# A change to a kernel

A Trainium2 kernel in raw Bass. Each change is traced through the code before it is run; then its result is given, and at the end why.

## The inputs

From the reference program:

~~~python
kernel_name = 'mk_flamingo_gated_d1_seqx_r8_4f330a'
~~~

The reference program's inputs, by name, type and shape:

~~~text
x: float32 [4, 256, 256]
ctx_1024: float32 [4, 64, 128]
mask_BxS2_bf1: bool [4, 64]
g_xattn: float32 [1]
g_ffn: float32 [1]
L0_xattn_Wq: float32 [256, 2048]
L0_xattn_Wk: float32 [128, 1024]
L0_xattn_Wv: float32 [128, 1024]
L0_xattn_Wo: float32 [2048, 256]
L0_ffn_gate_w: float32 [4, 256]
L0_ffn_w1: float32 [4, 512, 256]
L0_ffn_w3: float32 [4, 512, 256]
L0_ffn_w2: float32 [4, 256, 512]
L0_ffn_sw1: float32 [256, 256]
L0_ffn_sw3: float32 [256, 256]
L0_ffn_sw2: float32 [256, 256]
~~~

## The kernel

This version passes the check below. Parts that the changes do not touch are left out, as marked.

~~~python
import math
from contextlib import ExitStack
import concourse.bass as bass
from concourse import mybir
F32 = mybir.dt.float32
F32R = mybir.dt.float32r
BF16 = mybir.dt.bfloat16
I32 = mybir.dt.int32
U32 = mybir.dt.uint32
U8 = mybir.dt.uint8
ALU = mybir.AluOpType
ACT = mybir.ActivationFunctionType
AX = mybir.AxisListType
P = 128
NB, T, D = 4, 256, 256
S, DV = 64, 128
NH, NG, HD = 16, 8, 128
KD = D // P
NT = NB * T // P
TPB = T // P
NE, H, HS = 4, 512, 256
JE, JS = H // P, HS // P
NM = JS + NE * JE
SW = NH * S
KVQ = 2 * HD + 2 * D
UPC = 2 * KD * P
FFC = UPC + D
REG = 2 * SW * KD
NBLK = 2 * NT + NE - 1
NJ = NT
NCOL = NE * NJ + NE - 1
RS = 4
SCALE = float(HD) ** -0.5
EPS = 1e-5
MASKED = 1e30
HALVES = [(0, 4), (4, 8)]
GROUPS = [(0, 4), (4, 8)]
FIRST = (2 * 4 * P - NE * (P - 1) + P - 1) // P
def wait(eng, sem, n):
    if isinstance(n, int) and n <= 0:
        return
    eng.wait_ge(sem, n)
def build(nc, x, ctxT_kv0, mask, gates, kvq, wo, gwT, ffn, ident_c, before_c, out):
    with ExitStack() as ctx:
        def sb(name, shape, dt=F32):
            return ctx.enter_context(nc.sbuf_tensor(name, shape, dt))
        def sem(name):
            return ctx.enter_context(nc.semaphore(name))
        reg = sb("reg", [P, 2 * NB * REG], F32R)
        reg_at = nc.sbuf_base - 2 * NB * REG * 4
        def over(name, at, shape, dt):
            return nc.alloc_sbuf_tensor_at(name, shape, dt, offset=reg_at + at * 4)
        x_sb = sb("x_sb", [P, NT * D])
        xT_hi = sb("xT_hi", [P, KD, NT * P], F32R)
        xT_lo = sb("xT_lo", [P, KD, NT * P], F32R)
        PT_hi = sb("PT_hi", [P, NG, P], F32R)
        PT_lo = sb("PT_lo", [P, NG, P], F32R)
        w_hi = sb("w_hi", [P, JS, FFC], F32R)
        w_lo = sb("w_lo", [P, JS, FFC], F32R)
# ... lines 60 to 64 left out
        before = sb("before", [P, NE * NE])
# ... lines 66 to 72 left out
        tg = sb("tg", [P, 2])
# ... lines 74 to 139 left out
        WE = JE * FFC
# ... lines 141 to 144 left out
        sT = [over("sT_first", SP3, [P, 2, JS, 4 * P], F32R), over("sT_rest", SP2 + 2048, [P, 2, JS, 4 * P], F32R)]
# ... lines 146 to 152 left out
        s_hid = hid_f
# ... lines 154 to 157 left out
        VT = probs[:, 1, 0:2 * NB * S].rearrange("p (s n) -> p s n", s=2)
# ... lines 159 to 164 left out
        x2d = nc.dram_tensor("x2d", (NT * P, D), F32, kind="Internal").ap()
        bankP, bankQ, bankR, bankS = [ctx.enter_context(nc.psum_tensor(f"bank{c}", [P, 2, 512], F32)) for c in "PQRS"]
        scores_ps = [bankP, bankQ]
        up_ps = [bankP, bankQ]
        su_ps = [(bankP[:, 0, :], bankP[:, 1, :]), (bankQ[:, 0, :], bankR[:, 0, :])]
        turn_ps = bankS[:, 0, :]
        y_acc = bankS[:, 1, 0:D]
        sd_ps = [bankQ[:, 1, 0:D], y_acc]
        x2t_ps = [bankS[:, int(n == NT - 2), 0:D] for n in range(NT)]
        pv_acc = [{NT - 3: bankP[:, 0, 0:D], NT - 2: bankP[:, 1, 0:D]}.get(n, y_acc) for n in range(NT)]
        route_ps = [bankQ[:, 1, :], bankR[:, 1, :]]
# ... lines 176 to 198 left out
        pv_ps, x1_ok, st2, mv2_ok = sem("pv_ps"), sem("x1_ok"), sem("st2"), sem("mv2_ok")
# ... lines 200 to 206 left out
        lists, route, spot_ok, sel_ok, comb_ok, wpart = sem("lists"), sem("route"), sem("spot_ok"), sem("sel_ok"), sem("comb_ok"), sem("wpart")
        selw_ok, tok_ps, wgt_ps, settled, list_ok = sem("selw_ok"), sem("tok_ps"), sem("wgt_ps"), sem("settled"), sem("list_ok")
        tokt_ok, wgt_ok, tok_ok = sem("tokt_ok"), sem("wgt_ok"), sem("tok_ok")
        s_up, s_silu, s_gate, s_hi, s_lo, s_dn = [sem(n) for n in ("s_up", "s_silu", "s_gate", "s_hi", "s_lo", "s_dn")]
        xf_ok, base_st = sem("xf_ok"), sem("base_st")
        gx_ld = [sem(f"gx_ld{i}") for i in range(4)]
        g_ps, g_hi, g_lo = sem("g_ps"), sem("g_hi"), sem("g_lo")
        u_ps, h_silu, h_gate, h_ps, h_hi, h_lo, y_ps, y_ok, y_add = [sem(n) for n in (
            "u_ps", "h_silu", "h_gate", "h_ps", "h_hi", "h_lo", "y_ps", "y_ok", "y_add")]
        def split3(eng, acc, l_hi, l_lo, r_hi, r_lo, start, stop, **kw):
            eng.matmul(acc, l_hi, r_hi, start=start, stop=False, **kw)
            eng.matmul(acc, l_hi, r_lo, start=False, stop=False, **kw)
            return eng.matmul(acc, l_lo, r_hi, start=False, stop=stop, **kw)
        def by_head(ap):
            return ap.rearrange("p (h s) -> p h s", s=S)
        def xtile(n):
            return x_sb[:, bass.ds(n * D, D)]
        def cols(n):
            return slice(n * P, (n + 1) * P)
        block = ctx.enter_context(nc.Block())
        @block.sync
        def _(sp):
# ... lines 229 to 235 left out
            def load_ffn(m):
                if m >= RS:
                    sp.wait_ge(wf_lo, m - RS + 1)
                s = (m + 2) % RS
                sp.dma_start(raw[:, s, :], ffn[m]).then_inc(ffn_ld[s], 16)
            def store_x2(n):
                sp.wait_ge(xn2_ok, n + 1)
                sp.dma_start(x2d[cols(n), :], xn2[:, n % 2, :]).then_inc(x2_st[n % 2], 16)
# ... lines 244 to 275 left out
                load_ffn(2 * n + 7)
            store_x2(6)
            store_x2(7)
            for n in range(NT):
                sp.wait_ge(xf_ok, n + 1)
                sp.dma_start(out[cols(n), :], xtile(n)).then_inc(base_st, 16)
            sp.wait_ge(base_st, 16 * NT)
            sp.wait_ge(y_add, 16 * NBLK)
        @block.tensor
        def _(pe):
            def keys_values(g, s, n):
                if isinstance(g, int) and g == 0:
# ... lines 288 to 356 left out
            def attend(n, q):
                if q == 0:
                    wait(pe, x1_ok, n if n < NT - 3 else NT - 3 if n == NT - 1 else 0)
                    if n == NT - 3:
                        pe.wait_ge(sub_ok, NT - 1)
                pe.wait_ge(pt_lo, n * 2 + q + 1)
                for g in range(q * NG // 2, (q + 1) * NG // 2):
                    mm = split3(pe, pv_acc[n], PT_hi[:, g, :], PT_lo[:, g, :], VO_hi[:, n // TPB, g, :], VO_lo[:, n // TPB, g, :],
                                g == 0, g == NG - 1)
                if q == 1:
                    mm.then_inc(pv_ps, 1)
# ... lines 368 to 374 left out
            def turn_x2(n):
                pe.wait_ge(xn2_ok, n + 1)
                if n == NT - 2:
                    pe.wait_ge(x1_ok, NT)
                else:
                    wait(pe, lg_rd, min(n, NT - 2))
                for k in range(KD):
                    mm = pe.transpose(x2t_ps[n][:, k * P:(k + 1) * P], xn2[:, n % 2, k * P:(k + 1) * P], ident[:, :])
                mm.then_inc(x2_ps, 1)
            def gate_logits(n):
                pe.wait_ge(x2_lo, n + 1)
                for k in range(KD):
                    for i, half in enumerate((xT_hi, xT_lo)):
                        mm = pe.matmul(x2t_ps[n][:, 0:2 * NE], half[:, k, cols(n)], gw[:, k, :], start=k + i == 0, stop=k + i == KD)
                mm.then_inc(lg_ps, 1)
            def shared_up(u, mat):
                hf, j = divmod(u, JS)
                t = slice(hf * 4 * P, (hf + 1) * 4 * P)
                pe.wait_ge(x2_lo, 4 * hf + 4)
                wait(pe, s_gate, u - 1)
                for k in range(KD):
                    c = slice((mat * KD + k) * P, (mat * KD + k + 1) * P)
                    mm = split3(pe, su_ps[j][mat], w_hi[:, j, c], w_lo[:, j, c], xT_hi[:, k, t], xT_lo[:, k, t], k == 0, k == KD - 1)
                mm.then_inc(s_up, 1)
            def shared_down(n):
                hf = n // 4
                pe.wait_ge(s_lo, JS * (hf + 1))
                wait(pe, xf_ok, n - 1)
                if n == 0:
                    pe.wait_ge(settled, 1)
                if n == 1:
                    pe.wait_ge(lg_rd, NT - 1)
                for j in range(JS):
                    mm = split3(pe, sd_ps[n % 2], sT[hf][:, 0, j, cols(n % 4)], sT[hf][:, 1, j, cols(n % 4)],
                                w_hi[:, j, UPC:FFC], w_lo[:, j, UPC:FFC], j == 0, j == JS - 1)
                mm.then_inc(s_dn, 1)
            def places(h):
                t0, t1 = GROUPS[h]
                pe.wait_ge(keep_ok, h + 1)
# ... lines 414 to 426 left out
            def token_table(h):
                pe.wait_ge(sel_ok, h + 1)
                if h == 0:
                    pe.wait_ge(pt_lo, 2 * NT)
                else:
                    pe.wait_ge(wgt_ok, 1)
                for t in range(GROUPS[h][1]):
                    for e in range(NE):
                        mm = pe.matmul(tab_ps[:, e, 0:2, :], spot[:, t * NE + e, :], sel[:, t * NE + e, :, :],
                                       start=t + e == 0, stop=t == GROUPS[h][1] - 1, skip_group_check=True)
                mm.then_inc(tok_ps, 1)
            def weight_table(h):
                pe.wait_ge(selw_ok, h + 1)
                if h == 0:
                    pe.wait_ge(settled, 2)
                else:
                    pe.wait_ge(tokt_ok, 2)
                for t in range(GROUPS[h][1]):
                    for e in range(NE):
                        mm = pe.matmul(tab_ps[:, e, 2:5, :], spot[:, t * NE + e, :], selw[:, t * NE + e, :, :],
                                       start=t + e == 0, stop=t == GROUPS[h][1] - 1, skip_group_check=True)
                mm.then_inc(wgt_ps, 1)
            def turn_block(i):
                pe.wait_ge(gx_ld[i % 4], 16 * (i // 4 + 1))
                if i == 0:
                    pe.wait_ge(lg_rd, NT)
                wait(pe, g_lo, i)
                for k in range(KD):
                    mm = pe.transpose(turn_ps[:, k * P:(k + 1) * P], x_blk[:, i % 4, k * P:(k + 1) * P], ident[:, :])
                mm.then_inc(g_ps, 1)
            def expert_of(i):
                if i in (0, FIRST):
                    pe.wait_ge(list_ok, 1 if i == 0 else 2)
                return pe.value_load(exp_of[0:1, i:i + 1], min_val=0, max_val=NE - 1)
            def up_block(i, e, between):
                pe.wait_ge(g_lo, i + 1)
                wait(pe, h_gate, i - 1)
                if i == 0:
                    pe.wait_ge(s_gate, 2 * JS)
                hi = e_hi[:, bass.ds(e, 1), :].rearrange("p a (j c) -> p (a j) c", c=FFC)
                lo = e_lo[:, bass.ds(e, 1), :].rearrange("p a (j c) -> p (a j) c", c=FFC)
                for mat in range(2):
# ... lines 469 to 475 left out
            def turn_hidden(i):
                pe.wait_ge(h_gate, i + 1)
                wait(pe, h_lo, i)
                for j in range(JE):
                    mm = pe.transpose(hid_ps[:, j * P:(j + 1) * P], hid_f[:, i % 2, j * P:(j + 1) * P], ident[:, :])
                mm.then_inc(h_ps, 1)
            def down_block(i, e):
                pe.wait_ge(h_lo, i + 1)
                wait(pe, y_ok, i)
                hi = e_hi[:, bass.ds(e, 1), :].rearrange("p a (j c) -> p (a j) c", c=FFC)
                lo = e_lo[:, bass.ds(e, 1), :].rearrange("p a (j c) -> p (a j) c", c=FFC)
                for j in range(JE):
                    o = slice(j * P, (j + 1) * P)
                    mm = split3(pe, y_acc, hT_hi[:, i % 2, o], hT_lo[:, i % 2, o], hi[:, j, UPC:FFC], lo[:, j, UPC:FFC],
                                j == 0, j == JE - 1)
                mm.then_inc(y_ps, 1)
# ... lines 492 to 534 left out
            attend(6, 1)
            turn_p(7, 1)
            gate_logits(4)
            attend(7, 0)
            turn_x2(5)
            attend(7, 1)
            pe.wait_ge(wf_lo, JS)
            pe.wait_ge(x1_ok, NT - 1)
            shared_up(0, 0)
            places(0)
            shared_up(0, 1)
            gate_logits(5)
            turn_x2(6)
            pe.wait_ge(pt_lo, 2 * NT)
            shared_up(1, 0)
            turn_x2(7)
            shared_up(1, 1)
            gate_logits(6)
            shared_up(2, 0)
            shared_up(2, 1)
            gate_logits(7)
            shared_down(0)
            shared_down(1)
            token_table(0)
            shared_up(3, 0)
            shared_up(3, 1)
            shared_down(2)
            shared_down(3)
            e = [expert_of(0)]
            shared_down(4)
            shared_down(5)
            shared_down(6)
            turn_block(0)
            shared_down(7)
            pe.wait_ge(wf_lo, NM)
            for i in range(NBLK):
                if i + 1 < NBLK:
                    turn_block(i + 1)
                if i == 1:
                    pe.wait_ge(xf_ok, NT)
                if i == 2:
                    token_table(1)
                up_block(i, e[i], lambda: turn_hidden(i - 1) if i > 0 else None)
                if i == 0:
# ... lines 579 to 582 left out
                    weight_table(0)
                if i > 0:
                    down_block(i - 1, e[i - 1])
                if i == 5:
                    weight_table(1)
            turn_hidden(NBLK - 1)
            down_block(NBLK - 1, e[NBLK - 1])
        @block.scalar
        def _(act):
            def split_wq(g, s, n):
                act.wait_ge(kvq_ld[s], (n + 1) * 16)
                wait(act, a_ps, (g - 1) * 2)
                act.copy(w_hi[:, s, 0:2 * D], raw_kvq[:, s, 2 * HD:KVQ]).then_inc(wq_hi, 1)
            def split_k(g, s):
                act.wait_ge(kv_ps, g + 1)
                act.copy(KT_hi[:, s, :], bankP[:, s, 0:NB * S]).then_inc(k_hi, 1)
# ... lines 599 to 630 left out
            def split_p(n, q):
                act.wait_ge(pt_ps, n * 2 + q + 1)
                act.copy(PT_hi[:, q * NG // 2:(q + 1) * NG // 2, :],
                         bankR[:, q, :].rearrange("p (g n) -> p g n", n=P)).then_inc(pt_hi, 1)
            def normal_x2(n):
                act.wait_ge(mrneg2_ok, n + 1)
                if n >= 2:
                    act.wait_ge(x2_ps, n - 1)
                    act.wait_ge(x2_st[n % 2], 16 * (n // 2))
                act.activation(xn2[:, n % 2, :], xtile(n), ACT.Identity, bias=mrneg2[:, n:n + 1], scale=rstd2[:, n:n + 1]).then_inc(xn2_ok, 1)
            def split_x2(n):
                act.wait_ge(x2_ps, n + 1)
                act.copy(xT_hi[:, :, cols(n)], x2t_ps[n].rearrange("p (k n) -> p k n", k=KD)).then_inc(x2_hi, 1)
            def split_w(m):
                s = (m + 2) % RS
                act.wait_ge(ffn_ld[s], (m // RS + 1) * 16)
                if m < JS:
                    act.wait_ge(a_ps, 2 * NG)
                    to = w_hi[:, m, :]
                else:
                    e, j = divmod(m - JS, JE)
                    act.wait_ge(*((sc_ps, 2 * TPB + e * TPB) if e < NE - 1 else (pv_ps, 2 * TPB)))
                    if e == NE - 2:
                        act.wait_ge(pv_ps, TPB)
                    to = e_hi[:, e, j * FFC:(j + 1) * FFC]
                act.copy(to, raw[:, s, :]).then_inc(wf_hi, 1)
            def raise_e(h):
                t0, t1 = GROUPS[h]
                act.wait_ge(lsub_ok, h + 1)
                act.activation(lexp[:, t0:t1, :], lsub[:, t0:t1, :], ACT.Exp).then_inc(lexp_ok, 1)
            def shared_silu(u):
                act.wait_ge(s_up, 2 * u + 1)
                if u == 0:
                    act.wait_ge(pv_ps, NT)
                wait(act, s_lo, u - 1)
                act.activation(s_hid[:, u % 2, :], su_ps[u % JS][0], ACT.Silu).then_inc(s_silu, 1)
            def shared_split(u):
                act.wait_ge(s_gate, u + 1)
                act.copy(sT[u // JS][:, 0, u % JS, :], s_hid[:, u % 2, :]).then_inc(s_hi, 1)
            def split_block(i):
                act.wait_ge(g_ps, i + 1)
                wait(act, u_ps, 2 * (i - 1))
                act.copy(gT_hi[:, i % 2, :], turn_ps[:, 0:D]).then_inc(g_hi, 1)
            def silu_block(i):
                act.wait_ge(u_ps, 2 * i + 1)
                if i == 0:
                    act.wait_ge(s_lo, 2 * JS)
                wait(act, h_ps, i - 1)
                act.activation(hid_f[:, i % 2, :], up_ps[i % 2][:, 0, :], ACT.Silu).then_inc(h_silu, 1)
            def split_hidden(i):
                act.wait_ge(h_ps, i + 1)
                if i == 0:
                    act.wait_ge(s_dn, NT)
                wait(act, y_ps, i - 1)
                act.copy(hT_hi[:, i % 2, :], hid_ps).then_inc(h_hi, 1)
            def tokens_of(i):
                if i in (0, FIRST):
                    act.wait_ge(list_ok, 1 if i == 0 else 2)
                    act.wait_ge(tokt_ok, 1 if i == 0 else 2)
                c = act.value_load(col[0:1, i:i + 1], min_val=0, max_val=(NE * NJ if i < FIRST else NCOL) - 1)
                act.copy(tok[:, i:i + 1], tok_tab[:, bass.ds(c, 1)]).then_inc(tok_ok, 1)
                return c
            def out_block(i, c):
                act.wait_ge(y_ps, i + 1)
                if i in (0, FIRST):
                    act.wait_ge(wgt_ok, 1 if i == 0 else 2)
                wait(act, y_add, 16 * (i - 3))
                act.activation(y_blk[:, i % 4, :], y_acc, ACT.Copy,
                               scale=(wgt_first if i < FIRST else wgt_tab)[:, bass.ds(c, 1)]).then_inc(y_ok, 1)
# ... lines 700 to 763 left out
            split_x2(5)
            raise_e(0)
            act.activation(warm[:, :], mhalf[:, 0:1], ACT.Silu)
            normal_x2(6)
            shared_silu(0)
            split_w(15)
            split_w(16)
            normal_x2(7)
            split_x2(6)
            shared_split(0)
            split_x2(7)
            shared_silu(1)
            split_w(17)
            shared_split(1)
            shared_silu(2)
            c = [tokens_of(0)]
            shared_split(2)
            shared_silu(3)
            c.append(tokens_of(1))
            shared_split(3)
            for i in range(2, FIRST - 1):
                c.append(tokens_of(i))
            raise_e(1)
            split_block(0)
            c.append(tokens_of(FIRST - 1))
            for i in range(NBLK):
                if i + 1 < NBLK:
                    split_block(i + 1)
                if i > 0:
                    split_hidden(i - 1)
                if i == 0:
                    act.activation(warm[:, :], mhalf[:, 0:1], ACT.Silu)
                if i > 1 and i + FIRST - 1 - (i == 2) < NBLK:
                    c.append(tokens_of(i + FIRST - 1 - (i == 2)))
                silu_block(i)
                if i > 0:
                    out_block(i - 1, c[i - 1])
                if i == 2:
                    c.append(tokens_of(FIRST + 1))
            split_hidden(NBLK - 1)
            out_block(NBLK - 1, c[NBLK - 1])
        @block.vector
        def _(dve):
            def split_kv(g, s):
                dve.wait_ge(k_hi, g + 1)
                dve.tensor_tensor(KT_lo[:, s, :], bankP[:, s, 0:NB * S], KT_hi[:, s, :].bitcast(F32), ALU.subtract)
                wait(dve, vo_ps, (g - 1) * 2)
                dve.tensor_copy(VT[:, s, :], bankP[:, s, NB * S:]).then_inc(kv_sb, 1)
            def evict_query_side(g):
# ... lines 813 to 872 left out
            def split_p(n, q):
                dve.wait_ge(pt_hi, n * 2 + q + 1)
                o = slice(q * NG // 2, (q + 1) * NG // 2)
                dve.tensor_tensor(PT_lo[:, o, :], bankR[:, q, :].rearrange("p (g n) -> p g n", n=P),
                                  PT_hi[:, o, :].bitcast(F32), ALU.subtract).then_inc(pt_lo, 1)
            def add_attention(n):
                dve.wait_ge(pv_ps, n + 1)
                b = n // TPB
                dve.scalar_tensor_tensor(xtile(n), pv_acc[n], tga[:, b:b + 1], xtile(n), ALU.mult, ALU.add).then_inc(x1_ok, 1)
            def statistics(n):
                dve.wait_ge(x1_ok, n + 1)
                dve.bn_stats(stats2[:, n * 6:n * 6 + 6], xtile(n)).then_inc(st2, 1)
            def aggregate(n):
                dve.wait_ge(st2, n + 1)
                dve.bn_aggr(mv2[:, n * 2:n * 2 + 2], stats2[:, n * 6:n * 6 + 6]).then_inc(mv2_ok, 1)
            def split_x2(n):
                dve.wait_ge(x2_hi, n + 1)
                dve.tensor_tensor(xT_lo[:, :, cols(n)], x2t_ps[n].rearrange("p (k n) -> p k n", k=KD),
                                  xT_hi[:, :, cols(n)].bitcast(F32), ALU.subtract).then_inc(x2_lo, 1)
            def read_logits(n):
                dve.wait_ge(lg_ps, n + 1)
                dve.tensor_reduce(logits[:, n, :], x2t_ps[n][:, 0:2 * NE].rearrange("p (i e) -> p e i", i=2), AX.X, ALU.add).then_inc(lg_rd, 1)
            def shared_gate(u):
                dve.wait_ge(s_silu, u + 1)
                dve.wait_ge(s_up, 2 * u + 2)
                dve.tensor_tensor(s_hid[:, u % 2, :], su_ps[u % JS][1], s_hid[:, u % 2, :], ALU.mult).then_inc(s_gate, 1)
            def shared_split(u):
                dve.wait_ge(s_hi, u + 1)
                dve.tensor_tensor(sT[u // JS][:, 1, u % JS, :], s_hid[:, u % 2, :],
                                  sT[u // JS][:, 0, u % JS, :].bitcast(F32), ALU.subtract).then_inc(s_lo, 1)
            def add_shared(n):
                dve.wait_ge(s_dn, n + 1)
                dve.scalar_tensor_tensor(xtile(n), sd_ps[n % 2], tg[:, 1:2], xtile(n), ALU.mult, ALU.add).then_inc(xf_ok, 1)
            def below_largest(h):
                t0, t1 = GROUPS[h]
                lg = logits[:, t0:t1, :]
                dve.wait_ge(lg_rd, t1)
                dve.tensor_reduce(lmax[:, t0:t1], lg, AX.X, ALU.max).then_inc(largest, 1)
                dve.wait_ge(largest, h + 1)
                dve.tensor_tensor(lsub[:, t0:t1, :], lg, lmax[:, t0:t1].unsqueeze(2).to_broadcast([P, t1 - t0, NE]),
                                  ALU.subtract).then_inc(lsub_ok, 1)
            def choose(h):
# ... lines 915 to 930 left out
                dve.wait_ge(route, k + 4)
                dve.tensor_reduce(rank[:, t0:t1, :], pairs(gt), AX.X, ALU.add).then_inc(route, 1)
                dve.wait_ge(route, k + 5)
                dve.tensor_scalar(keep16[:, t0:t1, :], rank[:, t0:t1, :], 2.0, None, ALU.is_lt).then_inc(keep_ok, 1)
                dve.tensor_scalar(rest[:, t0:t1, :], rank[:, t0:t1, :], 2.0, None, ALU.is_ge).then_inc(wpart, 1)
                dve.tensor_scalar(keep[:, t0:t1, :], rank[:, t0:t1, :], 2.0, tg[:, 1:2], ALU.is_lt, ALU.mult).then_inc(wpart, 1)
                dve.wait_ge(wpart, h * 8 + 1)
                dve.tensor_tensor(rest[:, t0:t1, :], rest[:, t0:t1, :], from_end[:, t0:t1].unsqueeze(2).to_broadcast([P, nt, NE]),
                                  ALU.mult).then_inc(wpart, 1)
            def settle(h):
                t0, t1 = GROUPS[h]
                a, z = t0 * NE, t1 * NE
                k = h * 9 + 5
                dve.wait_ge(place_done, h + 1)
                dve.wait_ge(wpart, h * 8 + 3)
                dve.tensor_tensor(place[:, a:z].rearrange("p (t e) -> p t e", e=NE), place_ps[h][:, t0:t1, :], rest[:, t0:t1, :],
                                  ALU.add).then_inc(route, 1)
                dve.tensor_scalar(count_i[:, :], count_ps[h], float(h * (P - 1)), None, ALU.add).then_inc(settled, 1)
                dve.wait_ge(route, k + 1)
                dve.tensor_scalar(slot[:, a:z], place[:, a:z], P - 1, None, ALU.bitwise_and).then_inc(route, 1)
                dve.tensor_scalar(blk[:, a:z], place[:, a:z], 7, None, ALU.logical_shift_right).then_inc(route, 1)
            def spots(h, t0, t1):
                a, z = t0 * NE, t1 * NE
                dve.wait_ge(route, h * 9 + 8)
                dve.tensor_tensor(spot[:, a:z, :], iota_j[:, :].unsqueeze(1).to_broadcast([P, z - a, P]),
                                  slot[:, a:z].unsqueeze(2).to_broadcast([P, z - a, P]), ALU.is_equal).then_inc(spot_ok, 1)
            def select(h):
                a, z = GROUPS[h][0] * NE, GROUPS[h][1] * NE
                n = z - a
                dve.tensor_tensor(hit[:, a:z, :], iota_j[:, 0:NJ].unsqueeze(1).to_broadcast([P, n, NJ]),
                                  blk[:, a:z].unsqueeze(2).to_broadcast([P, n, NJ]), ALU.is_equal).then_inc(route, 1)
                dve.wait_ge(route, h * 9 + 9)
                dve.wait_ge(spot_ok, 2 * h + 2)
                dve.tensor_tensor(sel[:, a:z, :, :], hit[:, a:z, :].unsqueeze(2).to_broadcast([P, n, 2, NJ]),
                                  val[:, a:z, 0:2].unsqueeze(3).to_broadcast([P, n, 2, NJ]), ALU.mult).then_inc(sel_ok, 1)
            def weigh(h):
                t0, t1 = GROUPS[h]
                a, z = t0 * NE, t1 * NE
                n, k = z - a, h * 8 + 3
                dve.wait_ge(lexp_ok, h + 1)
                dve.tensor_reduce(lsum[:, t0:t1], lexp[:, t0:t1, :], AX.X, ALU.add).then_inc(wpart, 1)
                dve.wait_ge(wpart, k + 1)
                dve.reciprocal(lrcp[:, t0:t1], lsum[:, t0:t1]).then_inc(wpart, 1)
                dve.wait_ge(wpart, k + 2)
                dve.tensor_tensor(lexp[:, t0:t1, :], lexp[:, t0:t1, :], lrcp[:, t0:t1].unsqueeze(2).to_broadcast([P, t1 - t0, NE]),
                                  ALU.mult).then_inc(wpart, 1)
# ... lines 977 to 1029 left out
            def read_tokens(h):
                dve.wait_ge(tok_ps, h + 1)
                with nc.allow_low_precision("small whole numbers"):
                    dve.tensor_reduce(tok_tab[:, 0:NE * NJ].rearrange("p (e j) -> p e j", e=NE),
                                      tab_ps[:, :, 0:2, :].rearrange("p e v j -> p e j v"), AX.X, ALU.add).then_inc(tokt_ok, 1)
                dve.wait_ge(tokt_ok, h + 1)
            def read_weights(h):
                dve.wait_ge(wgt_ps, h + 1)
                dve.tensor_reduce((wgt_first, wgt_tab)[h][:, 0:NE * NJ].rearrange("p (e j) -> p e j", e=NE),
                                  tab_ps[:, :, 2:5, :].rearrange("p e v j -> p e j v"), AX.X, ALU.add).then_inc(wgt_ok, 1)
            def split_block(i):
                dve.wait_ge(g_hi, i + 1)
                dve.tensor_tensor(gT_lo[:, i % 2, :], turn_ps[:, 0:D], gT_hi[:, i % 2, :].bitcast(F32), ALU.subtract).then_inc(g_lo, 1)
            def gate_block(i):
                dve.wait_ge(h_silu, i + 1)
                dve.wait_ge(u_ps, 2 * i + 2)
                dve.tensor_tensor(hid_f[:, i % 2, :], up_ps[i % 2][:, 1, :], hid_f[:, i % 2, :], ALU.mult).then_inc(h_gate, 1)
            def split_hidden(i):
                dve.wait_ge(h_hi, i + 1)
                dve.tensor_tensor(hT_lo[:, i % 2, :], hid_ps, hT_hi[:, i % 2, :].bitcast(F32), ALU.subtract).then_inc(h_lo, 1)
# ... lines 1050 to 1131 left out
            split_p(6, 1)
            statistics(5)
            aggregate(5)
            split_p(7, 0)
            split_x2(4)
            add_attention(6)
            statistics(6)
            split_p(7, 1)
            aggregate(6)
            read_logits(4)
            below_largest(0)
            choose(0)
            split_x2(5)
            add_attention(7)
            statistics(7)
            aggregate(7)
            settle(0)
            spots(0, 0, 2)
            read_logits(5)
            shared_gate(0)
            split_x2(6)
            spots(0, 2, 4)
            split_x2(7)
            shared_gate(1)
            shared_split(0)
            read_logits(6)
            shared_split(1)
            select(0)
            list_first()
            shared_gate(2)
            read_logits(7)
            read_tokens(0)
            add_shared(0)
            shared_split(2)
            add_shared(1)
            below_largest(1)
            shared_gate(3)
            add_shared(2)
            shared_split(3)
            add_shared(3)
            add_shared(4)
            weigh(0)
            add_shared(5)
            split_block(0)
            add_shared(6)
            add_shared(7)
            choose(1)
            for i in range(NBLK):
                if i + 1 < NBLK:
                    split_block(i + 1)
                if i == 2:
                    read_tokens(1)
                if i > 0:
                    split_hidden(i - 1)
                gate_block(i)
                if i == 0:
                    settle(1)
                    spots(1, 4, 6)
                    spots(1, 6, 8)
                if i == 1:
                    read_weights(0)
                    select(1)
                    list_rest()
                if i == 4:
                    weigh(1)
                if i == 5:
                    read_weights(1)
            split_hidden(NBLK - 1)
        @block.gpsimd
        def _(pool):
            def split_wq(g, s):
                pool.wait_ge(wq_hi, g + 1)
                pool.tensor_tensor(w_lo[:, s, 0:2 * D], raw_kvq[:, s, 2 * HD:KVQ], w_hi[:, s, 0:2 * D].bitcast(F32),
                                   ALU.subtract).then_inc(wq_lo, 1)
            def finish_x(h):
                t0, t1 = HALVES[h]
# ... lines 1208 to 1215 left out
            def scale_x2(n):
                pool.wait_ge(mv2_ok, n + 1)
                pool.tensor_scalar(vare2[:, n:n + 1], mv2[:, n * 2 + 1:n * 2 + 2], EPS, None, ALU.add).then_inc(vare2_ok, 1)
                pool.wait_ge(vare2_ok, n + 1)
                pool.tensor_tensor(rstd2[:, n:n + 1], vare2[:, n:n + 1], mhalf[:, n:n + 1], ALU.pow).then_inc(rstd2_ok, 1)
                pool.wait_ge(rstd2_ok, n + 1)
                pool.tensor_scalar(mrneg2[:, n:n + 1], mv2[:, n * 2:n * 2 + 1], -1.0, rstd2[:, n:n + 1], ALU.mult, ALU.mult).then_inc(mrneg2_ok, 1)
            def split_w(m):
                pool.wait_ge(wf_hi, m + 1)
                if m < JS:
                    lo, hi = w_lo[:, m, :], w_hi[:, m, :]
                else:
                    e, j = divmod(m - JS, JE)
                    lo, hi = (w[:, e, j * FFC:(j + 1) * FFC] for w in (e_lo, e_hi))
                pool.tensor_tensor(lo, raw[:, (m + 2) % RS, :], hi.bitcast(F32), ALU.subtract).then_inc(wf_lo, 1)
            def gather(i):
                if i in (0, FIRST):
                    for s in range(2):
                        pool.wait_ge(x2_st[s], 32 if i == 0 else 64)
                pool.wait_ge(tok_ok, i + 1)
                wait(pool, g_ps, i - 3)
                pool.indirect_dma_start(out=x_blk[:, i % 4, :], out_offset=None, in_=x2d[:, :],
                                        in_offset=bass.IndirectOffsetOnAxis(ap=tok[:, i:i + 1], axis=0),
                                        bounds_check=NT * P - 1).then_inc(gx_ld[i % 4], 16)
            def scatter(i):
                pool.wait_ge(y_ok, i + 1)
                if i == 0:
                    pool.wait_ge(base_st, 16 * NT)
                wait(pool, y_add, 16 * i)
                pool.indirect_dma_start(out=out[:, :], out_offset=bass.IndirectOffsetOnAxis(ap=tok[:, i:i + 1], axis=0),
                                        in_=y_blk[:, i % 4, :], in_offset=None, bounds_check=NT * P - 1,
                                        compute_op=ALU.add).then_inc(y_add, 16)
            pool.memset(ones16[:, :], 1.0).then_inc(made_ok, 1)
            pool.iota(iota_j[:, :], [[1, P]], base=0, channel_multiplier=0, allow_small_or_imprecise_dtypes=True)
# ... lines 1250 to 1285 left out
            scale_x2(5)
            split_w(13)
            scale_x2(6)
            pool.wait_ge(wpart, 3)
            split_w(14)
            scale_x2(7)
            split_w(15)
            split_w(16)
            split_w(17)
            for i in range(FIRST):
                gather(i)
            for i in range(NBLK):
                scatter(i)
                if i + FIRST < NBLK:
                    gather(i + FIRST)
def kernel(x, ctx_1024, mask_BxS2_bf1, g_xattn, g_ffn, L0_xattn_Wq, L0_xattn_Wk, L0_xattn_Wv, L0_xattn_Wo,
# ... lines 1302 to 1332 left out
    for name, v in arrays.items():
        v = np.ascontiguousarray(v)
        feed[f"{name}_dram"] = v
        args.append(nc.dram_tensor(f"{name}_dram", v.shape, _mybir.dt.from_np(v.dtype), kind="ExternalInput").ap())
    out = nc.dram_tensor("out_dram", (NB * T, D), F32, kind="ExternalOutput").ap()
# ... lines 1338 to 1341 left out
~~~

## The check

Each version is built for the chip and then run in the instruction-level simulator with its race detector on. The run must end, and the outputs must be finite and agree with the reference within bounds. A version can fail by a data race, a semaphore race, a deadlock, NaN or inf, wrong values, a read of memory that it has not written, or a refusal by the build. The simulator fills memory that was never written with NaN and refuses most reads of bytes that still belong to an earlier tile.

## Change 1, to the kernel above

~~~diff
--- before.py
+++ after.py
@@ -35,6 +35,7 @@
 MASKED = 1e30
 HALVES = [(0, 4), (4, 8)]
 GROUPS = [(0, 4), (4, 8)]
+NF = 4
 FIRST = (2 * 4 * P - NE * (P - 1) + P - 1) // P
 def wait(eng, sem, n):
     if isinstance(n, int) and n <= 0:
@@ -166,10 +167,12 @@
         bankP, bankQ, bankR, bankS = [ctx.enter_context(nc.psum_tensor(f"bank{c}", [P, 2, 512], F32)) for c in "PQRS"]
         scores_ps = [bankP, bankQ]
         up_ps = [bankP, bankQ]
-        su_ps = [(bankP[:, 0, :], bankP[:, 1, :]), (bankQ[:, 0, :], bankR[:, 0, :])]
+        su_ps = [(bankP[:, 0, :], bankP[:, 1, :]), (bankQ[:, 0, :], bankR[:, 0, :]),
+                 (bankQ[:, 0, :], bankQ[:, 1, :]), (bankP[:, 0, :], bankP[:, 1, :])]
         turn_ps = bankS[:, 0, :]
         y_acc = bankS[:, 1, 0:D]
-        sd_ps = [bankQ[:, 1, 0:D], y_acc]
+        sd_ps = [b[:, h, 0:D] for b, h in ((bankQ, 1), (bankS, 1), (bankQ, 0), (bankR, 0),
+                                           (bankR, 1), (bankS, 0), (bankR, 0), (bankS, 1))]
         x2t_ps = [bankS[:, int(n == NT - 2), 0:D] for n in range(NT)]
         pv_acc = [{NT - 3: bankP[:, 0, 0:D], NT - 2: bankP[:, 1, 0:D]}.get(n, y_acc) for n in range(NT)]
         route_ps = [bankQ[:, 1, :], bankR[:, 1, :]]
@@ -209,6 +212,8 @@
         tokt_ok, wgt_ok, tok_ok = sem("tokt_ok"), sem("wgt_ok"), sem("tok_ok")
         s_up, s_silu, s_gate, s_hi, s_lo, s_dn = [sem(n) for n in ("s_up", "s_silu", "s_gate", "s_hi", "s_lo", "s_dn")]
         xf_ok, base_st = sem("xf_ok"), sem("base_st")
+        back_ld, last_st = sem("back_ld"), sem("last_st")
+        sd_half = sem("sd_half")
         gx_ld = [sem(f"gx_ld{i}") for i in range(4)]
         g_ps, g_hi, g_lo = sem("g_ps"), sem("g_hi"), sem("g_lo")
         u_ps, h_silu, h_gate, h_ps, h_hi, h_lo, y_ps, y_ok, y_add = [sem(n) for n in (
@@ -276,11 +281,21 @@
                 load_ffn(2 * n + 7)
             store_x2(6)
             store_x2(7)
-            for n in range(NT):
+            sp.wait_ge(x1_ok, NT)
+            sp.dma_start(out[NF * P:, :].rearrange("(t p) d -> p t d", p=P),
+                         x_sb[:, NF * D:].rearrange("p (t d) -> p t d", d=D)).then_inc(base_st, 16)
+            for n in range(NF):
                 sp.wait_ge(xf_ok, n + 1)
                 sp.dma_start(out[cols(n), :], xtile(n)).then_inc(base_st, 16)
-            sp.wait_ge(base_st, 16 * NT)
+            sp.wait_ge(base_st, 16 * (NF + 1))
             sp.wait_ge(y_add, 16 * NBLK)
+            sp.dma_start(x_sb[:, NF * D:].rearrange("p (t d) -> p t d", d=D),
+                         out[NF * P:, :].rearrange("(t p) d -> p t d", p=P)).then_inc(back_ld, 16)
+            for n in range(NF, NT):
+                sp.wait_ge(xf_ok, n + 1)
+                sp.dma_start(out[cols(n), :], xtile(n)).then_inc(last_st, 16)
+            sp.wait_ge(y_add, 16 * NBLK)
+            sp.wait_ge(last_st, 16 * (NT - NF))
         @block.tensor
         def _(pe):
             def keys_values(g, s, n):
@@ -391,23 +406,31 @@
                 hf, j = divmod(u, JS)
                 t = slice(hf * 4 * P, (hf + 1) * 4 * P)
                 pe.wait_ge(x2_lo, 4 * hf + 4)
-                wait(pe, s_gate, u - 1)
+                if u >= JS:
+                    pe.wait_ge(h_gate, NBLK - 1 if u == JS else NBLK)
                 for k in range(KD):
                     c = slice((mat * KD + k) * P, (mat * KD + k + 1) * P)
-                    mm = split3(pe, su_ps[j][mat], w_hi[:, j, c], w_lo[:, j, c], xT_hi[:, k, t], xT_lo[:, k, t], k == 0, k == KD - 1)
+                    mm = split3(pe, su_ps[u][mat], w_hi[:, j, c], w_lo[:, j, c], xT_hi[:, k, t], xT_lo[:, k, t], k == 0, k == KD - 1)
                 mm.then_inc(s_up, 1)
-            def shared_down(n):
-                hf = n // 4
-                pe.wait_ge(s_lo, JS * (hf + 1))
-                wait(pe, xf_ok, n - 1)
-                if n == 0:
+            def shared_down(n, j):
+                hf = n // NF
+                if n == 0 and j == 0:
+                    pe.wait_ge(s_lo, JS)
                     pe.wait_ge(settled, 1)
-                if n == 1:
+                if n == 1 and j == 0:
                     pe.wait_ge(lg_rd, NT - 1)
-                for j in range(JS):
-                    mm = split3(pe, sd_ps[n % 2], sT[hf][:, 0, j, cols(n % 4)], sT[hf][:, 1, j, cols(n % 4)],
-                                w_hi[:, j, UPC:FFC], w_lo[:, j, UPC:FFC], j == 0, j == JS - 1)
-                mm.then_inc(s_dn, 1)
+                if n == NF and j == 0:
+                    pe.wait_ge(s_lo, JS + 1)
+                if n == NF + 2 and j == 0:
+                    pe.wait_ge(h_lo, NBLK)
+                if n == NT - 1 and j == 0:
+                    pe.wait_ge(y_ok, NBLK)
+                if n in (NF, NF + 2) and j == 1:
+                    pe.wait_ge(s_lo, JS + 2 + (n - NF) // 2)
+                mm = split3(pe, sd_ps[n], sT[hf][:, 0, j, cols(n % NF)], sT[hf][:, 1, j, cols(n % NF)],
+                            w_hi[:, j, UPC:FFC], w_lo[:, j, UPC:FFC], j == 0, j == JS - 1)
+                if j == JS - 1:
+                    mm.then_inc(s_dn, 1)
             def places(h):
                 t0, t1 = GROUPS[h]
                 pe.wait_ge(keep_ok, h + 1)
@@ -462,7 +485,7 @@
                 pe.wait_ge(g_lo, i + 1)
                 wait(pe, h_gate, i - 1)
                 if i == 0:
-                    pe.wait_ge(s_gate, 2 * JS)
+                    pe.wait_ge(s_gate, JS)
                 hi = e_hi[:, bass.ds(e, 1), :].rearrange("p a (j c) -> p (a j) c", c=FFC)
                 lo = e_lo[:, bass.ds(e, 1), :].rearrange("p a (j c) -> p (a j) c", c=FFC)
                 for mat in range(2):
@@ -535,44 +558,37 @@
             attend(6, 1)
             turn_p(7, 1)
             gate_logits(4)
+            places(0)
             attend(7, 0)
             turn_x2(5)
             attend(7, 1)
             pe.wait_ge(wf_lo, JS)
             pe.wait_ge(x1_ok, NT - 1)
             shared_up(0, 0)
-            places(0)
             shared_up(0, 1)
             gate_logits(5)
             turn_x2(6)
             pe.wait_ge(pt_lo, 2 * NT)
             shared_up(1, 0)
-            turn_x2(7)
+            token_table(0)
             shared_up(1, 1)
             gate_logits(6)
-            shared_up(2, 0)
-            shared_up(2, 1)
+            turn_x2(7)
+            shared_down(0, 0)
+            shared_down(0, 1)
             gate_logits(7)
-            shared_down(0)
-            shared_down(1)
-            token_table(0)
-            shared_up(3, 0)
-            shared_up(3, 1)
-            shared_down(2)
-            shared_down(3)
+            for n in range(1, NF):
+                shared_down(n, 0)
+                shared_down(n, 1)
             e = [expert_of(0)]
-            shared_down(4)
-            shared_down(5)
-            shared_down(6)
             turn_block(0)
-            shared_down(7)
             pe.wait_ge(wf_lo, NM)
             for i in range(NBLK):
                 if i + 1 < NBLK:
                     turn_block(i + 1)
                 if i == 1:
-                    pe.wait_ge(xf_ok, NT)
-                if i == 2:
+                    pe.wait_ge(xf_ok, NF)
+                if i == 3:
                     token_table(1)
                 up_block(i, e[i], lambda: turn_hidden(i - 1) if i > 0 else None)
                 if i == 0:
@@ -583,10 +599,18 @@
                     weight_table(0)
                 if i > 0:
                     down_block(i - 1, e[i - 1])
-                if i == 5:
+                if i == 6:
                     weight_table(1)
             turn_hidden(NBLK - 1)
+            shared_up(2, 0)
             down_block(NBLK - 1, e[NBLK - 1])
+            shared_up(2, 1)
+            shared_up(3, 0)
+            shared_up(3, 1)
+            pe.wait_ge(g_lo, NBLK)
+            for j in range(JS):
+                for n in range(NF, NT):
+                    shared_down(n, j)
         @block.scalar
         def _(act):
             def split_wq(g, s, n):
@@ -662,11 +686,16 @@
                 act.wait_ge(s_up, 2 * u + 1)
                 if u == 0:
                     act.wait_ge(pv_ps, NT)
-                wait(act, s_lo, u - 1)
-                act.activation(s_hid[:, u % 2, :], su_ps[u % JS][0], ACT.Silu).then_inc(s_silu, 1)
+                if u >= JS:
+                    act.wait_ge(h_ps, NBLK - 1 if u == JS else NBLK)
+                act.activation(s_hid[:, (u + u // JS) % 2, :], su_ps[u][0], ACT.Silu).then_inc(s_silu, 1)
             def shared_split(u):
                 act.wait_ge(s_gate, u + 1)
-                act.copy(sT[u // JS][:, 0, u % JS, :], s_hid[:, u % 2, :]).then_inc(s_hi, 1)
+                act.copy(sT[u // JS][:, 0, u % JS, :], s_hid[:, (u + u // JS) % 2, :]).then_inc(s_hi, 1)
+            def shared_split_half(hf):
+                act.wait_ge(s_gate, 4 + hf)
+                c = slice(hf * 2 * P, (hf + 1) * 2 * P)
+                act.copy(sT[1][:, 0, 1, c], s_hid[:, 0, c]).then_inc(s_hi, 1)
             def split_block(i):
                 act.wait_ge(g_ps, i + 1)
                 wait(act, u_ps, 2 * (i - 1))
@@ -674,13 +703,13 @@
             def silu_block(i):
                 act.wait_ge(u_ps, 2 * i + 1)
                 if i == 0:
-                    act.wait_ge(s_lo, 2 * JS)
+                    act.wait_ge(s_lo, JS)
                 wait(act, h_ps, i - 1)
                 act.activation(hid_f[:, i % 2, :], up_ps[i % 2][:, 0, :], ACT.Silu).then_inc(h_silu, 1)
             def split_hidden(i):
                 act.wait_ge(h_ps, i + 1)
                 if i == 0:
-                    act.wait_ge(s_dn, NT)
+                    act.wait_ge(s_dn, NF)
                 wait(act, y_ps, i - 1)
                 act.copy(hT_hi[:, i % 2, :], hid_ps).then_inc(h_hi, 1)
             def tokens_of(i):
@@ -764,28 +793,24 @@
             split_x2(5)
             raise_e(0)
             act.activation(warm[:, :], mhalf[:, 0:1], ACT.Silu)
+            split_w(15)
             normal_x2(6)
             shared_silu(0)
-            split_w(15)
             split_w(16)
-            normal_x2(7)
             split_x2(6)
             shared_split(0)
+            normal_x2(7)
+            shared_silu(1)
+            c = [tokens_of(0)]
+            split_w(17)
+            c.append(tokens_of(1))
             split_x2(7)
-            shared_silu(1)
-            split_w(17)
             shared_split(1)
-            shared_silu(2)
-            c = [tokens_of(0)]
-            shared_split(2)
-            shared_silu(3)
-            c.append(tokens_of(1))
-            shared_split(3)
             for i in range(2, FIRST - 1):
                 c.append(tokens_of(i))
-            raise_e(1)
             split_block(0)
             c.append(tokens_of(FIRST - 1))
+            raise_e(1)
             for i in range(NBLK):
                 if i + 1 < NBLK:
                     split_block(i + 1)
@@ -793,15 +818,24 @@
                     split_hidden(i - 1)
                 if i == 0:
                     act.activation(warm[:, :], mhalf[:, 0:1], ACT.Silu)
-                if i > 1 and i + FIRST - 1 - (i == 2) < NBLK:
-                    c.append(tokens_of(i + FIRST - 1 - (i == 2)))
+                if i == 3:
+                    c.append(tokens_of(FIRST))
+                if i == 4:
+                    c.append(tokens_of(FIRST + 2))
+                if i > 4 and i + FIRST - 1 < NBLK:
+                    c.append(tokens_of(i + FIRST - 1))
                 silu_block(i)
                 if i > 0:
                     out_block(i - 1, c[i - 1])
-                if i == 2:
-                    c.append(tokens_of(FIRST + 1))
+                if i in (3, 4):
+                    c.append(tokens_of(FIRST + 1 if i == 3 else FIRST + 3))
             split_hidden(NBLK - 1)
+            shared_silu(2)
             out_block(NBLK - 1, c[NBLK - 1])
+            shared_split(2)
+            shared_silu(3)
+            shared_split_half(0)
+            shared_split_half(1)
         @block.vector
         def _(dve):
             def split_kv(g, s):
@@ -895,14 +929,27 @@
             def shared_gate(u):
                 dve.wait_ge(s_silu, u + 1)
                 dve.wait_ge(s_up, 2 * u + 2)
-                dve.tensor_tensor(s_hid[:, u % 2, :], su_ps[u % JS][1], s_hid[:, u % 2, :], ALU.mult).then_inc(s_gate, 1)
+                o = (u + u // JS) % 2
+                dve.tensor_tensor(s_hid[:, o, :], su_ps[u][1], s_hid[:, o, :], ALU.mult).then_inc(s_gate, 1)
+            def shared_gate_half(hf):
+                c = slice(hf * 2 * P, (hf + 1) * 2 * P)
+                if hf == 0:
+                    dve.wait_ge(s_silu, 4)
+                    dve.wait_ge(s_up, 8)
+                dve.tensor_tensor(s_hid[:, 0, c], su_ps[3][1][:, c], s_hid[:, 0, c], ALU.mult).then_inc(s_gate, 1)
+            def shared_split_half(hf):
+                c = slice(hf * 2 * P, (hf + 1) * 2 * P)
+                dve.wait_ge(s_hi, 4 + hf)
+                dve.tensor_tensor(sT[1][:, 1, 1, c], s_hid[:, 0, c], sT[1][:, 0, 1, c].bitcast(F32), ALU.subtract).then_inc(s_lo, 1)
             def shared_split(u):
                 dve.wait_ge(s_hi, u + 1)
-                dve.tensor_tensor(sT[u // JS][:, 1, u % JS, :], s_hid[:, u % 2, :],
+                dve.tensor_tensor(sT[u // JS][:, 1, u % JS, :], s_hid[:, (u + u // JS) % 2, :],
                                   sT[u // JS][:, 0, u % JS, :].bitcast(F32), ALU.subtract).then_inc(s_lo, 1)
             def add_shared(n):
                 dve.wait_ge(s_dn, n + 1)
-                dve.scalar_tensor_tensor(xtile(n), sd_ps[n % 2], tg[:, 1:2], xtile(n), ALU.mult, ALU.add).then_inc(xf_ok, 1)
+                if n == NF:
+                    dve.wait_ge(back_ld, 16)
+                dve.scalar_tensor_tensor(xtile(n), sd_ps[n], tg[:, 1:2], xtile(n), ALU.mult, ALU.add).then_inc(xf_ok, 1)
             def below_largest(h):
                 t0, t1 = GROUPS[h]
                 lg = logits[:, t0:t1, :]
@@ -1132,6 +1179,7 @@
             split_p(6, 1)
             statistics(5)
             aggregate(5)
+            choose(0)
             split_p(7, 0)
             split_x2(4)
             add_attention(6)
@@ -1140,63 +1188,64 @@
             aggregate(6)
             read_logits(4)
             below_largest(0)
-            choose(0)
+            settle(0)
             split_x2(5)
+            spots(0, 0, 2)
             add_attention(7)
             statistics(7)
+            spots(0, 2, 4)
             aggregate(7)
-            settle(0)
-            spots(0, 0, 2)
+            select(0)
+            shared_gate(0)
             read_logits(5)
-            shared_gate(0)
+            list_first()
+            read_tokens(0)
             split_x2(6)
-            spots(0, 2, 4)
+            shared_split(0)
+            shared_gate(1)
+            read_logits(6)
             split_x2(7)
-            shared_gate(1)
-            shared_split(0)
-            read_logits(6)
             shared_split(1)
-            select(0)
-            list_first()
-            shared_gate(2)
             read_logits(7)
-            read_tokens(0)
-            add_shared(0)
-            shared_split(2)
-            add_shared(1)
             below_largest(1)
-            shared_gate(3)
-            add_shared(2)
-            shared_split(3)
-            add_shared(3)
-            add_shared(4)
-            weigh(0)
-            add_shared(5)
             split_block(0)
-            add_shared(6)
-            add_shared(7)
-            choose(1)
+            for n in range(NF):
+                add_shared(n)
             for i in range(NBLK):
                 if i + 1 < NBLK:
                     split_block(i + 1)
-                if i == 2:
-                    read_tokens(1)
+                if i == 0:
+                    choose(1)
                 if i > 0:
                     split_hidden(i - 1)
+                if i == 1:
+                    spots(1, 4, 6)
+                if i == 2:
+                    select(1)
                 gate_block(i)
                 if i == 0:
                     settle(1)
-                    spots(1, 4, 6)
-                    spots(1, 6, 8)
+                    weigh(0)
                 if i == 1:
                     read_weights(0)
-                    select(1)
+                    spots(1, 6, 8)
+                if i == 2:
                     list_rest()
-                if i == 4:
+                if i == 3:
+                    read_tokens(1)
+                if i == 5:
                     weigh(1)
-                if i == 5:
+                if i == 6:
                     read_weights(1)
             split_hidden(NBLK - 1)
+            shared_gate(2)
+            shared_split(2)
+            shared_gate_half(0)
+            shared_gate_half(1)
+            shared_split_half(0)
+            shared_split_half(1)
+            for n in range(NF, NT):
+                add_shared(n)
         @block.gpsimd
         def _(pool):
             def split_wq(g, s):
@@ -1240,7 +1289,7 @@
             def scatter(i):
                 pool.wait_ge(y_ok, i + 1)
                 if i == 0:
-                    pool.wait_ge(base_st, 16 * NT)
+                    pool.wait_ge(base_st, 16 * (NF + 1))
                 wait(pool, y_add, 16 * i)
                 pool.indirect_dma_start(out=out[:, :], out_offset=bass.IndirectOffsetOnAxis(ap=tok[:, i:i + 1], axis=0),
                                         in_=y_blk[:, i % 4, :], in_offset=None, bounds_check=NT * P - 1,
@@ -1286,15 +1335,22 @@
             scale_x2(5)
             split_w(13)
             scale_x2(6)
-            pool.wait_ge(wpart, 3)
             split_w(14)
+            split_w(15)
             scale_x2(7)
-            split_w(15)
             split_w(16)
+            gather(0)
+            gather(1)
             split_w(17)
-            for i in range(FIRST):
+            for i in range(2, FIRST):
                 gather(i)
-            for i in range(NBLK):
+            scatter(0)
+            scatter(1)
+            gather(FIRST)
+            scatter(2)
+            gather(FIRST + 1)
+            gather(FIRST + 2)
+            for i in range(3, NBLK):
                 scatter(i)
                 if i + FIRST < NBLK:
                     gather(i + FIRST)
~~~

### Trace

1. Hunks, in order.
- `NF = 4` is added. `su_ps` gets four entries (banks P, Q/R, Q, P) and `sd_ps` eight (Q1, S1, Q0, R0, R1, S0, R0, S1). New semaphores are `back_ld`, `last_st` and `sd_half`.
- sync: x1 tiles 4–7 go to `out` early, tiles 0–3 after `xf_ok`. After all scatters the rows are loaded back, stored again and counted in `last_st`.
- tensor: `shared_up` and `shared_down` get new waits. Shared halves 2 and 3 move behind the expert loop. `places(0)` and `token_table(0)` move earlier, `token_table(1)` to i == 3 and `weight_table(1)` to i == 6.
- scalar: `s_hid` slot is `(u + u // JS) % 2`; half splits are added; `tokens_of` is reordered, with `tokens_of(FIRST)` at i == 3.
- vector: halves are added; `choose(0)`, `settle(0)`, `spots` and `select` move; `weigh(0)`, `choose(1)`, `list_rest` and `read_tokens(1)` move into other trips.
- gpsimd: base count is `16 * (NF + 1)`, `wait_ge(wpart, 3)` is dropped, gathers and scatters are reordered.

2. Constants. NT = 8, NBLK = 2·8 + 4 − 1 = 19. FIRST = (1024 − 508 + 127) // 128 = 643 // 128 = 5. JS = 2.

3. Sync. `base_st` receives 1 + 4 DMAs, 80 in all, and both waits ask 16·5 = 80, so partial increments cannot satisfy them. The Trainium skill (DMA page) says only the full count means the data landed; 80 is the full count. The back load follows `sp.wait_ge(y_add, 16 * NBLK)`. `add_shared(4)` waits `back_ld` 16, later tiles follow on the same queue, and each final store waits `xf_ok`. Earlier readers of x tiles 4–7 (`normal_x2`, `statistics`) are upstream of the last scatter. Closed.

4. PSUM for the first half. `shared_down(0)` writes Q1 after `settled` 1. `shared_down(1)` writes S1 after `lg_rd` 7, the read of tile 6. `shared_down(2)` and `(3)` write Q0 and R0, last read by silu and gate of u = 1; `s_lo` 2 covers both. `up_block(1)` reuses Q after `pe.wait_ge(xf_ok, NF)`. Closed.

5. Pool order. Gathers are 0, 1, then 2–4, scatters 0, 1, gather 5, scatter 2, gathers 6, 7, scatter 3, gather 8, and so on. Every index from 0 to 18 occurs once. Gather i still waits `g_ps` i − 3 for its slot. The dropped `wpart` wait: `scale_x2(6)` waits `mv2_ok` 7, signalled by `aggregate(6)`, which vector issues after the moved `choose(0)`; what the wait guarded lies partly in omitted lines. No finding here.

6. Scalar list of c. Before the loop tokens 0, 1, 2, 3 and 4 are appended. i = 3 appends 5 and, after `out_block(2)`, 6. i = 4 appends 7 and 8; i = 5 appends 9; i = 14 appends 18. Indices match positions. The count is right; the waits inside `tokens_of(5)` remain to be tested.

7. Can `tokens_of(5)` be satisfied where it stands? It takes the branch `if i in (0, FIRST)` and waits `list_ok` 2 and `tokt_ok` 2. In scalar trip i = 3 the order is `split_block(4)`, `split_hidden(2)`, `tokens_of(5)`, `silu_block(3)`.
- The printed source of `tokt_ok` is `read_tokens(h)`: `read_tokens(0)` gives 1, `read_tokens(1)` gives 2.
- Vector trip i = 3 runs `split_block(4)`, `split_hidden(2)`, `gate_block(3)` and only then `if i == 3: read_tokens(1)`.
- `gate_block(3)` begins with `dve.wait_ge(h_silu, i + 1)`, that is 4. The fourth increment of `h_silu` belongs to `silu_block(3)`.
- `silu_block(3)` stands behind `tokens_of(5)` on the scalar queue.

The cycle: scalar holds at `tokt_ok` 2, vector holds at `h_silu` 4, and each needs the instruction behind the other's wait. In the old order `read_tokens(1)` stood in trip 2 ahead of `gate_block(2)`, and `tokens_of(5)` ahead of `silu_block(2)`, so the cycle did not exist. The Trainium skill's PSUM page states that the ScalarE and VectorE queues are strict FIFO, so neither engine passes its wait. `token_table(1)` itself is not the obstacle: its `sel_ok` 2 comes from `select(1)` in trip 2.

8. Does something stop earlier? The vector order of `choose(1)` and `weigh(0)` is reversed. Printed `wpart` increments: three in `choose`, three in `weigh`, with part of `weigh` left out. The stride is 8 per h: `dve.wait_ge(wpart, h * 8 + 1)` in `choose`, `h * 8 + 3` in `settle`, and base k = h·8 + 3 in `weigh`.
- Old order: `choose(0)` gives 3 and the `weigh(0)` group brings it to 8, so `choose(1)` adding its first brings 9, which is exactly its wait.
- New order: `choose(1)` runs at the head of trip i = 0, before `gate_block(0)`; `weigh(0)` runs after `settle(1)` in the same trip. At `choose(1)` the printed count is 3 from `choose(0)`, plus two from its own `rest` and `keep`, making 5. It then waits for 9.

The missing increments include at least the three printed in `weigh(0)`, later on this same queue. If the total of 8 for h = 0 is exact, the other two come from omitted lines; even if those were all early the count would be 7, below 9. Vector then waits on itself in trip 0. `settle(1)` with its wait for 11 would face the same shortage.

9. Effect of step 8 on the others. With vector stopped in trip 0, `gate_block(0)` never runs, `h_gate` stays 0, `turn_hidden(0)` waits on tensor, and no `y_ok` is given, so scatter 0 waits. Nothing outside vector raises `wpart` in the printed lines.

10. Remaining places. `choose(0)` ahead of `below_largest(0)`: the head of `choose` is left out, so its logits reads are not judged. `places(0)` before `attend(7, 0)`: its body is partly left out; its `keep_ok` wait comes from `choose(0)`, earlier on vector than anything that needs `attend(7, 0)`. `read_tokens(0)` before `split_x2(6)`: it needs `token_table(0)`, which follows `turn_x2(6)` and `shared_up(1, 0)` on tensor. `turn_x2(6)` waits `x1_ok` 8, given earlier by `add_attention(7)`, and `shared_up(1, 0)` needs only `x2_lo` 4 and `pt_lo` 16. No cycle there.

11. Tail banks. `shared_up(2)` uses Q after `h_gate` 18 (block 17, odd, bank Q) and `shared_up(3)` uses P after 19. Tail sd tiles use R1, S0, R0 and S1 with waits for `g_lo` 19, `h_lo` 19 and `y_ok` 19. The shared hidden slot for u = 2 is 1, freed by `h_ps` 18; for u = 3 it is 0, freed by 19. No fault.

12. Weighing. Two faults of one kind remain. `choose(1)` in trip 0 waits for `wpart` increments that stand behind it in `weigh(0)`; it is met first, though its exact count touches omitted lines. Independently, `tokens_of(5)` and `gate_block(3)` wait on each other in trip 3 on every schedule, by printed lines. No printed line shows an earlier race. The forecast is that the engines stop waiting for one another.

Verdict before the run: it deadlocks (chance of passing: 3 in 100).

### Result

The version deadlocked.

~~~text
DeadlockException: Deadlock detected!
simulate(): machine quiescent with 14 timeline(s) still parked — deadlock:
  Core 0: DVE waits for an instruction of its own.
  The program has branches, so an instruction said to be still to come may never run.
  Core 0: DVE is stuck at I-5367 (TensorTensor, kernel.py:985): wpart (Sem181) is 5 and must be >= 9. DVE I-5367 (TensorTensor, kernel.py:985) would add 1, but DVE is stuck at it; 10 more instructions would add to it.
  Core 0: ACT is stuck at I-4340 (EventSemaphore, just before kernel.py:714): h_ps (Sem211) is 0 and must be >= 1. PE I-1150 (Matmult, kernel.py:503) would add 1, but comes 3 instructions after I-1147, where PE is stuck; 18 more instructions would add to it.
  Core 0: PE is stuck at I-1147 (Matmult, kernel.py:503): h_gate (Sem210) is 0 and must be >= 1. DVE I-5370 (TensorTensor, kernel.py:1093) would add 1, but comes 2 instructions after I-5367, where DVE is stuck; 18 more instructions would add to it.
  Core 0: PL is stuck at I-5762 (EventSemaphore, just before kernel.py:1294): y_ok (Sem215) is 0 and 
~~~

## Trying a fix

Step 8 found it: DVE holds at `wpart` 5, below 9, in `choose(1)`. The ten pending increments fit five per `weigh`, so `weigh(0)` must precede `choose(1)`. Step 7's cycle lies behind it: `read_tokens(1)` must precede `gate_block(3)`. Both are mended; the message is cut at PL's `y_ok`.

~~~diff
--- before.py
+++ after.py
@@ -1212,4 +1212,5 @@
             for n in range(NF):
                 add_shared(n)
+            weigh(0)
             for i in range(NBLK):
                 if i + 1 < NBLK:
@@ -1223,8 +1224,9 @@
                 if i == 2:
                     select(1)
+                if i == 3:
+                    read_tokens(1)
                 gate_block(i)
                 if i == 0:
                     settle(1)
-                    weigh(0)
                 if i == 1:
                     read_weights(0)
@@ -1232,6 +1234,4 @@
                 if i == 2:
                     list_rest()
-                if i == 3:
-                    read_tokens(1)
                 if i == 5:
                     weigh(1)
~~~

`weigh(0)` likely brings `wpart` from 3 to 8, so the first increment of `choose(1)` gives 9. `tok_ps` 2 comes from `token_table(1)`, ahead of `up_block(3)`, so `read_tokens(1)` can finish before `gate_block(3)` and release `tokens_of(5)`. The risks are where the left-out lines call `expert_of(5)`, what memory `selw` shares, and the shared tail, which has not yet run. The printed orders close, so a pass is likelier than not. Chance of passing: 77 in 100.

The patched version passed the check.

The pass confirms that the patched orders let every wait end; neither move was run alone, nor the patched version on a chip. It cures both faults, but gives up the later place of `weigh(0)` and `read_tokens(1)`. "must precede `choose(1)`" holds only for the thresholds as written: renumbering them would also serve. "must precede `gate_block(3)`" is likewise too strong: by the printed lines `tokens_of(FIRST)` could go behind `silu_block(3)` instead, though that was not run.

## Why change 1 failed

The deciding rule comes from the code: a wait on an in-order engine cannot be met by increments behind it there. The old order `choose(0)`, `weigh(0)`, `choose(1)` protected the stride of 8. The second cycle needs the same rule across two engines; having `read_tokens(1)` in trip 2 kept it away. The Trainium skill's PSUM page gives strict FIFO for VectorE and ScalarE, so a chip would hang too.

The trace in hindsight. The forecast of a deadlock was right, and step 8 decided it. Its proviso on the left-out lines of `weigh` is settled: ten further increments for two calls make five each, so the total of 8 before the old `choose(1)` holds.

Step 7's cycle was not reached in the first run, because vector parked in trip 0; it follows from the printed lines, and the patched version lacks it. Step 12 ranked the two rightly. Steps 5, 10 and 11 rested partly on left-out lines. The first run stopped before the tail of step 11; the patched version ran through it and passed, so no fault showed there.

To carry over. When calls are reordered on an engine, recount the thresholds of every counting semaphore that they share in the new issue order. Check for each wait that as many increments as it needs stand ahead of it on that engine, or can run on another engine that does not itself wait, directly or through others, for something behind this wait.
